# A change to a kernel

A Trainium2 kernel in Tile. Each change is traced through the code before it is run; then its result is given, and at the end why.

## The inputs

From the reference program:

~~~python
kernel_name = 'mk_conv_attn_hybrid_d2_conv_nchw128_5bd47a'
~~~

The reference program's inputs, by name, type and shape:

~~~text
x: float32 [16, 128, 64, 64]
L0_conv_W_in: float32 [128, 512]
L0_conv_conv_w: float32 [256, 4]
L0_conv_conv_b: float32 [256]
L0_conv_W_xproj: float32 [256, 40]
L0_conv_W_dt: float32 [8, 256]
L0_conv_b_dt: float32 [256]
L0_conv_A_log: float32 [256, 16]
L0_conv_D_param: float32 [256]
L0_conv_W_out: float32 [256, 128]
L1_attn_W_kv: float32 [2048, 128]
L1_attn_q_proj: float32 [8, 128]
L1_ffn_gate_w: float32 [64, 128]
L1_ffn_gate_b: float32 [64]
L1_ffn_weight1: float32 [64, 129, 512]
L1_ffn_weight2: float32 [64, 513, 128]
~~~

## The kernel

This version passes the check below. Parts that the changes do not touch are left out, as marked.

~~~python
from contextlib import ExitStack
import concourse.bass as bass
import concourse.tile as tile
from concourse import mybir
from concourse.masks import make_identity
from concourse._compat import with_exitstack
F32 = mybir.dt.float32
BF16 = mybir.dt.bfloat16
AF = mybir.ActivationFunctionType
ALU = mybir.AluOpType
PSUM = bass.MemoryType.PSUM
DRAM = bass.MemoryType.DRAM
P = 128
L = 512
NEG = -3.0e38
OFF = -1.0e30
EXP_LN = "natural_log_exp_and_others"
class InOrder:
    def __init__(self, tc, engine):
        self.tc, self.engine = tc, engine
    def __getattr__(self, name):
        f = getattr(self.engine, name)
        return lambda *args, **kw: self.tc.keep_in_program_order(f(*args, **kw))
def bc(ap, shape):
    return ap.to_broadcast(list(shape))
@with_exitstack
def conv_attn_hybrid(ctx: ExitStack, tc: tile.TileContext, x, w_in, conv_w, conv_b, w_xproj, w_dt, b_dt,
                     a_log, d_param, w_out, w_kv, q_proj, gate_w, gate_b, weight1, weight2, out):
    nc = tc.nc
    NB, C, HH, WW = x.shape
    T = HH * WW
    NBLK = T // L
    NCH = T // P
    DI = w_in.shape[1] // 2
    NH2 = DI // P
    R, N = w_dt.shape[0], a_log.shape[1]
    NX = R + 2 * N
    KC = conv_w.shape[1]
    HD = q_proj.shape[0]
    E = gate_w.shape[0]
    HID = weight1.shape[2]
    NHB = HID // P
    O = weight2.shape[2]
    GC = C // 32
# ... lines 45 to 47 left out
    dram = ctx.enter_context(tc.tile_pool(name="dram", bufs=1, space=DRAM))
    t1_d = dram.tile([NB, C, T], F32, name="t1_d")
    t2_d = dram.tile([NB, C, T], F32, name="t2_d")
    g_d = dram.tile([NB // 2, P, T], F32, name="g_d")
    o_d = dram.tile([NB, E, O], F32, name="o_d")
    const = ctx.enter_context(tc.tile_pool(name="const", bufs=1))
    ident = const.tile([P, P], F32, name="ident")
    make_identity(nc, ident)
    ones = const.tile([P, P], F32, name="ones")
    nc.gpsimd.memset(ones, 1.0)
    mean_w = const.tile([P, P], F32, name="mean_w")
    nc.gpsimd.memset(mean_w, 1.0 / C)
    eps = const.tile([P, 1], F32, name="eps")
    nc.gpsimd.memset(eps, 1e-5)
    with ExitStack() as st:
        wp = st.enter_context(tc.tile_pool(name="wp", bufs=1))
        ps = st.enter_context(tc.tile_pool(name="ps", bufs=3, space=PSUM))
        acc = st.enter_context(tc.tile_pool(name="acc", bufs=1, space=PSUM))
        yps = st.enter_context(tc.tile_pool(name="yps", bufs=1, space=PSUM))
        bps = st.enter_context(tc.tile_pool(name="bps", bufs=1, space=PSUM))
        PE, DVE, ACT, POOL, SP = (InOrder(tc, e) for e in (nc.tensor, nc.vector, nc.scalar, nc.gpsimd, nc.sync))
        cmat = wp.tile([P, P], F32, name="cmat")
        nc.vector.tensor_tensor(cmat, ident, mean_w, ALU.subtract)
        identb = wp.tile([P, P], BF16, name="identb")
        nc.vector.tensor_copy(identb, ident)
        maskb = wp.tile([P, P], BF16, name="maskb")
        gmat = wp.tile([P, P], F32, name="gmat")
# ... lines 75 to 80 left out
        wc = wp.tile([P, KC, DI], F32, name="wc")
        wz = wp.tile([P, DI], F32, name="wz")
        wx = wp.tile([P, NH2, NX], F32, name="wx")
        wdt = wp.tile([R, DI], F32, name="wdt")
        wo = wp.tile([P, NH2, C], F32, name="wo")
        a_neg = wp.tile([P, NH2, N], F32, name="a_neg")
        cb = wp.tile([P, NH2], F32, name="cb")
        bdt = wp.tile([P, NH2], F32, name="bdt")
        dpar = wp.tile([P, NH2], F32, name="dpar")
        wk = wp.tile([P, HD, P], F32, name="wk")
        wv = wp.tile([P, HD, P], F32, name="wv")
        q1 = wp.tile([P, 4, 2, 32], F32, name="q1")
        e1 = wp.tile([P, L // P * 4, 2, 32], F32, name="e1")
        lh = [wp.tile([P, L], F32, name=f"lh{u}") for u in range(2)]
        rh = wp.tile([P, 4, L], F32, name="rh")
        carry = wp.tile([P, L // P, P], F32, name="carry")
        negc = wp.tile([P, 1], F32, name="negc")
        nc.vector.memset(negc, NEG)
        nc.vector.memset(q1, 0.0)
        nc.vector.memset(e1, 0.0)
        nc.vector.memset(carry, 0.0)
        for u in range(2):
            nc.vector.memset(lh[u], 0.0)
            nc.vector.memset(lh[u][64 * u : 64 * u + 32, :], -1.0)
            nc.vector.tensor_scalar(lh[u][64 * u : 64 * u + 32, :], lh[u][64 * u : 64 * u + 32, :],
                                    ident[64 * u : 64 * u + 32, 64 * u + 4 : 64 * u + 5], None, ALU.mult)
        nc.vector.memset(rh, 0.0)
        for x in range(4):
            nc.vector.tensor_copy(rh[:, x, :], bc(ident[:, x : x + 1], [P, L]))
        for x in range(4):
            nc.vector.tensor_copy(rh[64:, x, :], bc(ident[64:, 64 + x : 65 + x], [64, L]))
# ... lines 112 to 122 left out
        with tc.tile_pool(name="prep", bufs=1) as prep:
            mask = prep.tile([P, P], F32, name="mask")
# ... lines 125 to 128 left out
            wxs = prep.tile([P, DI], F32, name="wxs")
            nc.sync.dma_start(wxs, w_in[:, :DI])
            cw = prep.tile([P, DI, KC], F32, name="cw")
# ... lines 132 to 134 left out
            qn = prep.tile([HD, P], F32, name="qn")
            nc.sync.dma_start(qn, q_proj)
            qt_ps = ps.tile([P, L], F32, tag="ps", name="qt_ps")
            nc.tensor.transpose(qt_ps[:, :HD], qn, ident[:HD, :HD])
            for g in range(2):
                nc.vector.tensor_copy(q1[:, :, g, g], qt_ps[:, 4 * g : 4 * g + 4])
            kvn = prep.tile([P, HD, 2, C], F32, name="kvn")
            nc.sync.dma_start(kvn, w_kv.rearrange("(h d two) c -> d h two c", h=HD, two=2))
            for j, dst in ((0, wk), (1, wv)):
                for g in range(HD // 4):
                    tp = ps.tile([P, 4, P], F32, tag="ps", name="kvt_ps")
# ... lines 146 to 148 left out
        xp = st.enter_context(tc.tile_pool(name="xp", bufs=1))
        xsp = st.enter_context(tc.tile_pool(name="xsp", bufs=2))
        xbp = st.enter_context(tc.tile_pool(name="xbp", bufs=2))
        mp = st.enter_context(tc.tile_pool(name="mp", bufs=2))
        m1 = st.enter_context(tc.tile_pool(name="m1", bufs=1))
        dap = st.enter_context(tc.tile_pool(name="dap", bufs=13))
        hp_ = st.enter_context(tc.tile_pool(name="hp", bufs=2))
        bcp = st.enter_context(tc.tile_pool(name="bcp", bufs=5))
        tmp = st.enter_context(tc.tile_pool(name="tmp", bufs=6))
        vp_ = st.enter_context(tc.tile_pool(name="vp", bufs=2))
        a1 = st.enter_context(tc.tile_pool(name="a1", bufs=1))
        stp = st.enter_context(tc.tile_pool(name="stp", bufs=2))
        bcd = st.enter_context(tc.tile_pool(name="bcd", bufs=3, space=DRAM))
        NK = NB * NBLK
        blocks, gn, res, att = {}, {}, {}, {}
        def load_exp():
            tc.keep_in_program_order(nc.scalar.preload_act_table_set(EXP_LN))
        def softplus(out_, in_, bias):
            ACT.activation(out_, in_, AF.Softplus, bias=bias)
        def bank(name):
            return ps.tile([P, L], F32, tag="ps", name=name)
        def short(name):
            return tmp.tile([P, L], F32, tag="tmp", name=name)
        def gn_load(b, i):
            if i == 0:
                gn[b] = dict(stats=stp.tile([P, NBLK, 6], F32, tag="stats", name="stats"))
            t = short("xs")
            SP.dma_start(t, x_f[b, :, bass.ts(i, L)])
            gn[b]["t"] = t
        def gn_stats(b, i):
            DVE.bn_stats(gn[b]["stats"][:, i, :], gn[b]["t"])
        def gn_end(b):
            mv = stp.tile([P, 2], F32, tag="mv", name="mv")
# ... lines 182 to 184 left out
            gs = stp.tile([P, 4], F32, tag="gs", name="gs")
# ... lines 186 to 195 left out
        def load_block(k):
            b, i = divmod(k, NBLK)
            t = xbp.tile([P, KC - 1 + L], F32, tag="xb", name="xb")
            if i == 0:
                POOL.memset(t[:, : KC - 1], 0.0)
                SP.dma_start(t[:, KC - 1 :], x_f[b, :, :L])
            else:
                SP.dma_start(t, x_f[b, :, i * L - (KC - 1) : (i + 1) * L])
            blocks[k] = dict(k=k, b=b, i=i, xb=t)
        def norm_block(k):
            w = blocks[k]
            t, gs = w["xb"], gn[w["b"]]["gs"]
            t = t[:, KC - 1 :] if w["i"] == 0 else t
            ACT.activation(t, t, AF.Identity, bias=gs[:, 1:2], scale=gs[:, 3:4])
        def conv(k, a):
            w = blocks[k]
            pt = w[f"xs{a}"] = bank("xs_ps")
            for t in range(KC):
                PE.matmul(pt, wc[:, t, bass.ts(a, P)], w["xb"][:, t : t + L], start=(t == 0), stop=(t == KC - 1))
        def conv_silu(k):
            w = blocks[k]
            xc = w["xc"] = mp.tile([P, NH2, L], F32, tag="xc", name="xc")
            for a in range(NH2):
                ACT.activation(xc[:, a, :], w[f"xs{a}"], AF.Silu, bias=cb[:, a : a + 1])
        def gate_silu(k):
            w = blocks[k]
            z = w["z"] = m1.tile([P, NH2, L], F32, tag="z", name="z")
            for a in range(NH2):
                pt = bank("z_ps")
                PE.matmul(pt, wz[:, bass.ts(a, P)], w["xb"][:, KC - 1 :], start=True, stop=True)
                ACT.activation(z[:, a, :], pt, AF.Silu)
        def xproj(k):
            w = blocks[k]
            pt = bank("dbl_ps")
            for a in range(NH2):
                PE.matmul(pt[:NX, :], wx[:, a, :], w["xc"][:, a, :], start=(a == 0), stop=(a == NH2 - 1))
            dbl = w["dbl"] = m1.tile([NX, L], F32, tag="dbl", name="dbl")
            ACT.copy(dbl, pt[:NX, :])
        def store_bc(k):
            w = blocks[k]
            w["bcs"] = bcd.tile([2 * N, L], F32, tag="bcs", name="bcs")
            SP.dma_start(w["bcs"], w["dbl"][R:, :])
        def delta(k):
            w = blocks[k]
            d = w["delta"] = mp.tile([P, NH2, L], F32, tag="delta", name="delta")
            for a in range(NH2):
                pt = bank("dt_ps")
                PE.matmul(pt, wdt[:, bass.ts(a, P)], w["dbl"][:R, :], start=True, stop=True)
                softplus(d[:, a, :], pt, bdt[:, a : a + 1])
        def delta_x(k):
            w = blocks[k]
            du = w["du"] = m1.tile([P, NH2, L], F32, tag="du", name="du")
            DVE.tensor_tensor(du, w["delta"], w["xc"], ALU.mult)
        def skip(k):
            xc = blocks[k]["xc"]
            for a in range(NH2):
                ACT.activation(xc[:, a, :], xc[:, a, :], AF.Copy, scale=dpar[:, a : a + 1])
        def load_bc(k, n):
            w = blocks[k]
            t = w["bc", n] = bcp.tile([P, 2, L], F32, tag="bc", name="bct")
            SP.dma_start(t, w["bcs"][n : n + N + 1 : N, :].partition_broadcast(P))
        def decay(k, n):
            w = blocks[k]
            da = w["da", n] = dap.tile([P, NH2, L], F32, tag="da", name="da")
            for a in range(NH2):
                ACT.activation(da[:, a, :], w["delta"][:, a, :], AF.Exp, scale=a_neg[:, a, n : n + 1])
        def product(k, n):
            w = blocks[k]
            bx = w["bx"] = bps.tile([P, NH2, L], F32, tag="bx", name="bx")
            DVE.tensor_tensor(bx, w["du"], bc(w["bc", n][:, 0:1, :], [P, NH2, L]), ALU.mult)
        def scan(k, n, between):
            w = blocks[k]
            b, i = w["b"], w["i"]
            if n == 0 and i == 0:
                gn[b]["state"] = stp.tile([P, N, NH2], F32, tag="state", name="state")
            bt, da, bx = w.pop(("bc", n)), w["da", n], w.pop("bx")
            h = w["h", n] = hp_.tile([P, NH2, L], F32, tag="h", name="h")
# ... lines 273 to 278 left out
        def keep_state(k, n):
            w = blocks[k]
            h = w.pop(("h", n))
            if w["i"] < NBLK - 1:
                POOL.tensor_copy(gn[w["b"]]["state"][:, n, :], h[:, :, L - 1])
        def add_y(k, n):
            w = blocks[k]
            if n < 0:
                w["y"] = yps.tile([P, L // P, DI], F32, tag="y", name="y_ps")
                src = w["xc"]
            else:
                src = w.pop(("da", n))
            for c in range(L // P):
                for a in range(NH2):
                    PE.matmul(w["y"][:, c, bass.ts(a, P)], src[:, a, bass.ts(c, P)], ident,
                              start=(n < 0 and c % 2 == 0 and a == 0), stop=(n == N - 1),
                              is_transpose=True, skip_group_check=True)
        def take_y(k):
            w = blocks[k]
            yt = w["yt"] = a1.tile([P, L // P, DI], F32, tag="wm", name="yt", bufs=2)
            for c in range(0, L // P, 2):
                ACT.copy(yt[:, c : c + 2, :], w["y"][:, c : c + 2, :])
        def turn_y(k):
            w = blocks[k]
            for a in range(NH2):
                yb = w[f"yb{a}"] = bank("yb_ps")
                for c in range(L // P):
                    PE.transpose(yb[:, bass.ts(c, P)], w["yt"][:, c, bass.ts(a, P)], ident)
        def gate(k):
            w = blocks[k]
            for a in range(NH2):
                DVE.tensor_tensor(w["z"][:, a, :], w[f"yb{a}"], w["z"][:, a, :], ALU.mult)
        def tokens_of(w):
            J = L // HH
            return res[w["b"]].rearrange("p (i j) -> p j i", j=WW)[:, w["i"] * J : (w["i"] + 1) * J, :]
        def out_proj(k):
            w = blocks[k]
            w["o"] = bank("o_ps")
            for a in range(NH2):
                PE.matmul(w["o"], wo[:, a, :], w["z"][:, a, :], start=(a == 0), stop=(a == NH2 - 1 and w["i"] == 0))
            if w["i"]:
                PE.matmul(w["o"].rearrange("p (j i) -> p j i", j=L // HH), ident, tokens_of(w), start=False, stop=True)
        def load_residual(b, part):
            if part == 0:
                res[b] = xp.tile([P, T], F32, tag="xt", name="xt")
            SP.dma_start(res[b][:, bass.ts(part, T // 4)], x_f[b, :, bass.ts(part, T // 4)])
        def store_residual(b, part):
            SP.dma_start(t1_d[b, :, bass.ts(part, T // 4)], res[b][:, bass.ts(part, T // 4)])
        def set_aside(k):
            w = blocks[k]
            o = short("o")
            ACT.copy(o, w["o"])
            w["o"] = o
        def add_aside(k):
            w = blocks.pop(k)
            xv = tokens_of(w)
            DVE.tensor_tensor(xv, xv, w["o"].rearrange("p (j i) -> p j i", j=L // HH), ALU.add)
        def put_back(k):
            w = blocks.pop(k)
            ACT.copy(tokens_of(w), w["o"].rearrange("p (j i) -> p j i", j=L // HH))
        def load_x(m):
            b, i = divmod(m, NBLK)
            s = att.setdefault(m, {})
            s["x"] = xsp.tile([P, L], F32, tag="xs1", name="xs1")
            SP.dma_start(s["x"], t1_d[b, :, bass.ts(i, L)])
        def ln_center(m):
            s = att[m]
            s["cen"] = bank("cen_ps")
            PE.matmul(s["cen"], cmat, s.pop("x"), start=True, stop=True)
        def ln_square(m):
            s = att[m]
            s["sq"] = short("sq")
            ACT.activation(s["sq"], s["cen"], AF.Square)
        def ln_var(m):
            s = att[m]
            s["var"] = bank("var_ps")
            PE.matmul(s["var"], mean_w, s.pop("sq"), start=True, stop=True)
        def ln_scale(m):
            s = att[m]
            s["rstd"] = short("rstd")
            ACT.activation(s["rstd"], s.pop("var"), AF.Ln, bias=eps)
            ACT.activation(s["rstd"], s["rstd"], AF.Exp, scale=-0.5)
        def ln_apply(m):
            s = att[m]
            s["xn"] = a1.tile([P, L], F32, tag="xn", name="xn", bufs=2)
            DVE.tensor_tensor(s["xn"], s.pop("cen"), s.pop("rstd"), ALU.mult)
        def key(m, h):
            s = att[m]
            kp = bank("k_ps")
            PE.matmul(kp, wk[:, h, :], s["xn"], start=True, stop=True)
            s["kt", h] = short("kt")
            ACT.activation(s["kt", h], kp, AF.Silu)
        def score(m, g):
            s = att[m]
            if g == 0:
                s["s"] = acc.tile([P, L], F32, tag="acc", name="s_ps")
            for j in range(4):
                PE.matmul(s["s"][32 * j : 32 * j + 32, :], q1[:, j, g, :], s.pop(("kt", 4 * g + j)),
                          start=(g == 0), stop=(g == 1))
        def score_max(m):
            b, i = divmod(m, NBLK)
            s = att[m]
            if i == 0:
                gn[b]["mx"] = stp.tile([P, 1], F32, tag="mx0", name="mx0")
                gn[b]["den"] = stp.tile([P, 1], F32, tag="den0", name="den0")
            s["e"] = a1.tile([P, L], F32, tag="e", name="e", bufs=2)
            mx = s["mx"] = a1.tile([P, L], F32, tag="mx", name="mx")
            DVE.tensor_tensor_scan(mx, bc(negc, [P, L]), s["s"], NEG if i == 0 else gn[b]["mx"], ALU.max, ALU.max)
            DVE.tensor_copy(gn[b]["mx"], mx[:, L - 1 : L])
            DVE.tensor_tensor(s["e"], s["s"], mx, ALU.subtract)
        def spread_weights(m):
            s = att[m]
            for u in range(2):
                for q in range(2):
                    r = 64 * u + 32 * q
                    SP.dma_start(lh[u][64 * u + 2 * q : 64 * u + 2 * q + 2, :], s["e"][r : r + 2, :])
        def score_exp(m):
            s = att[m]
            s["w"] = short("w")
            ACT.activation(s["w"], s["e"], AF.Exp)
        def score_sum(m):
            b, i = divmod(m, NBLK)
            s = att[m]
            DVE.tensor_tensor_scan(s["mx"], bc(ones[:, 0:1], [P, L]), s["w"], 0.0 if i == 0 else gn[b]["den"],
                                   ALU.mult, ALU.add)
            DVE.tensor_copy(gn[b]["den"], s["mx"][:, L - 1 : L])
        def turn_weights(m):
            s = att[m]
            et = bank("et_ps")
            w = s.pop("w")
            for c in range(L // P):
                PE.transpose(et[:, bass.ts(c, P)], w[:, bass.ts(c, P)], ident)
            etv = et.rearrange("p (n q) -> p n q", q=32)[:, :, 0:2]
            ACT.copy(e1.rearrange("p n g q -> p n (g q)")[:, :, 0::33], etv)
        def score_log(m):
            s = att[m]
            ACT.activation(s["mx"], s["mx"], AF.Ln)
            ACT.activation(s["e"], s["mx"], AF.Exp, scale=-1.0)
        def spread_log(m):
            s = att[m]
            mx = s.pop("mx")
            for u in range(2):
                for q in range(2):
                    r = 64 * u + 32 * q
                    SP.dma_start(rh[64 * u + 4 : 64 * u + 5, 2 * q : 2 * q + 2, :], mx[r : r + 2, :])
        def value(m, c, g):
            s = att[m]
            if g == 0:
                s["v", c] = vp_.tile([P, HD, P], F32, tag="v", name="v")
            hs = bass.ts(g, 4)
            vp = ps.tile([P, 4, P], F32, tag="ps", name="v_ps")
            PE.matmul(vp.rearrange("p h d -> p (h d)"), s["xn"][:, bass.ts(c, P)],
                      wv[:, hs, :].rearrange("p h d -> p (h d)"), start=True, stop=True)
            ACT.activation(s["v", c][:, hs, :], vp, AF.Silu)
        def weights(m, c):
            s = att[m]
            wm = s["wm", c] = a1.tile([P, 2, 2, 2, P], F32, tag="wm", name="wm", bufs=2)
            for u in range(2):
                rp = bank("w_ps")
                PE.matmul(rp, identb, bc(maskb.unsqueeze(1), [P, 4, P]), start=True, stop=False)
                PE.matmul(rp, lh[u][:, bass.ts(c, P)], rh[:, :, bass.ts(c, P)],
                          start=False, stop=True)
                ACT.activation(wm[:, u].rearrange("p q g t -> p (q g t)"), rp, AF.Exp)
        def attend(m, c):
            s = att[m]
            if c % 2 == 0:
                s["o"] = acc.tile([P, L], F32, tag="acc", name="ao_ps")
            cols, v, wm = bass.ts(c % 2, P), s.pop(("v", c)), s.pop(("wm", c))
            for h in range(HD):
                g, j = divmod(h, 4)
                PE.matmul(s["o"][:, cols], v[:, h, :], wm[:, j // 2, j % 2, g, :], start=(c % 2 == 0 and h == 0),
                          stop=(h == HD - 1), skip_group_check=True)
            cp = s["cp", c] = bank("carry_ps")
            for g in range(2):
                for j in range(4):
                    PE.matmul(cp[32 * j : 32 * j + 32, :P], e1[:, 4 * c + j, g, :], v[:, 4 * g + j, :],
                              start=(g == 0), stop=(g == 1))
        def carry_on(m, c):
            s = att[m]
            cp = s.pop(("cp", c))
            if m % NBLK == 0 and c == 0:
                DVE.tensor_copy(carry[:, 0, :], cp[:, :P])
            else:
                DVE.tensor_tensor(carry[:, c, :], carry[:, (c - 1) % 4, :], cp[:, :P], ALU.add)
        def attend_before(m, c):
            s = att[m]
            if m % NBLK or c:
                PE.matmul(s["o"][:, bass.ts(c % 2, P)], carry[:, (c - 1) % 4, :], s["e"][:, bass.ts(c, P)], start=False,
                          stop=True, skip_group_check=True)
        def finish(m, half):
            b, i = divmod(m, NBLK)
            s = att[m] if half == 0 else att.pop(m)
            xs = s["x"][:, bass.ts(half, L // 2)]
            DVE.scalar_tensor_tensor(xs, s["o"][:, : L // 2], 1.0 / HD, xs, ALU.mult, ALU.add)
            SP.dma_start(t2_d[b, :, i * L + half * (L // 2) : i * L + (half + 1) * (L // 2)], xs)
        LAG = NBLK + 1
        LEAD, LEAD_BC = 8, 3
        order = [(k, n) for k in range(NK) for n in range(N)]
        made = 0
        def decays(k, n, count, lead=LEAD):
            nonlocal made
            for _ in range(count):
                if made < len(order) and made <= k * N + n + lead and order[made][0] in blocks \
                        and "delta" in blocks[order[made][0]]:
                    decay(*order[made])
                    made += 1
# ... lines 485 to 505 left out
        for k in range(NK + LAG + 1):
# ... lines 507 to 515 left out
            def between(n):
                if n == 6 and m is not None:
                    score_sum(m)
                if n == 15 and nxt is not None:
                    delta_x(nxt)
            def beside(n):
                if n == 0:
                    if mp_ is not None:
                        attend_before(mp_, 1)
                    if prev is not None:
# ... lines 526 to 580 left out
                if n == 7:
                    if mp_ is not None:
                        attend_before(mp_, 3)
                    if nxt is not None:
                        conv(nxt, 1)
                    decays(k, n, 2)
                    if m is not None:
                        score_log(m)
                    if nxt is not None:
                        conv_silu(nxt)
                    if mp_ is not None:
                        carry_on(mp_, 3)
                if n == 8:
# ... lines 594 to 598 left out
                    if nxt is not None:
                        xproj(nxt)
                    if m is not None:
                        value(m, 0, 1)
                if n == 9:
                    if cur is not None:
# ... lines 605 to 607 left out
                if n == 10:
                    if mn is not None:
                        ln_center(mn)
                        ln_square(mn)
                    if nxt is not None:
                        delta(nxt)
                    if mn is not None:
                        ln_var(mn)
                    load_exp()
                if n == 11:
                    if mn is not None:
                        ln_scale(mn)
                if n == 12:
                    if mn is not None:
                        ln_apply(mn)
                    if m is not None:
                        weights(m, 0)
                if n == 13:
                    if i == 1 and prev is not None:
                        add_aside(prev)
                    if m is not None:
                        weights(m, 1)
                        attend(m, 0)
                        attend_before(m, 0)
                if n == 14:
                    if m is not None:
                        attend(m, 1)
                        carry_on(m, 0)
                if n == 15:
                    if stat is not None:
                        gn_stats(*stat)
                    if m is not None:
                        carry_on(m, 1)
            for n in range(N):
# ... lines 642 to 656 left out
                if n == 4 and m is not None:
                    spread_weights(m)
# ... lines 659 to 662 left out
                if n == 8 and m is not None:
                    spread_log(m)
                if n == 8 and nxt is not None:
                    store_bc(nxt)
                if n == 8 and mn is not None:
# ... lines 668 to 676 left out
    ff = ctx.enter_context(tc.tile_pool(name="ff", bufs=1))
    pooled = ff.tile([P, E, 32], F32, name="pooled")
    nc.gpsimd.memset(pooled, 0.0)
    with ExitStack() as st:
        PE, DVE, ACT, POOL, SP = (InOrder(tc, e) for e in (nc.tensor, nc.vector, nc.scalar, nc.gpsimd, nc.sync))
        CB = L // P
        NG = CB * 2
        LATE = 12
        AHEAD = 5
        xps = st.enter_context(tc.tile_pool(name="rxps", bufs=2, space=PSUM))
        lps = st.enter_context(tc.tile_pool(name="rlps", bufs=1, space=PSUM))
        sps = st.enter_context(tc.tile_pool(name="rsps", bufs=1, space=PSUM))
        acc = st.enter_context(tc.tile_pool(name="racc", bufs=1, space=PSUM))
        big = st.enter_context(tc.tile_pool(name="big", bufs=2))
        tsp = st.enter_context(tc.tile_pool(name="tsp", bufs=12))
        xnp = st.enter_context(tc.tile_pool(name="xnp", bufs=LATE + 3))
        rp_ = st.enter_context(tc.tile_pool(name="rp", bufs=2))
        def bank():
            return sps.tile([P, CB, P], F32, tag="s", name="s_ps")
        cmat = rp_.tile([P, P], F32, name="cmat2", bufs=1)
        DVE.tensor_tensor(cmat, ident, mean_w, ALU.subtract)
        gn = rp_.tile([E, C], F32, name="gn", bufs=1)
        SP.dma_start(gn, gate_w)
        gb = rp_.tile([P, 1], F32, name="gb", bufs=1)
# ... lines 701 to 704 left out
        gt = rp_.tile([P, E], F32, name="gt", bufs=1)
# ... lines 706 to 708 left out
        gtc = rp_.tile([P, E], F32, name="gtc", bufs=1)
        DVE.tensor_copy(gtc, gc_ps[:, 0, :E])
        tc.keep_in_program_order(nc.scalar.preload_act_table_set(EXP_LN))
        NIT = NB // 2 * NBLK
        blk, pair = {}, {}
        def load_tokens(it):
            p, i = divmod(it, NBLK)
            w = blk[it] = {}
            w["t"] = [tsp.tile([P, L], F32, tag="t", name="t") for _ in range(2)]
            for j in range(2):
                SP.dma_start(w["t"][j], t2_d[2 * p + j, :, bass.ts(i, L)])
        def turn(it):
            w = blk[it]
            w["x"] = xps.tile([P, CB, 2, P], F32, tag="x", name="x_ps")
            for c in range(CB):
                for j in range(2):
                    PE.transpose(w["x"][:, c, j, :], w["t"][j][:, bass.ts(c, P)], ident)
        def logits(it):
            w = blk[it]
            w["l"] = lps.tile([P, NG, E], F32, tag="l", name="l_ps")
            for c in range(CB):
                for j in range(2):
                    PE.matmul(w["l"][:, 2 * c + j, :], w["t"][j][:, bass.ts(c, P)], gtc, start=True, stop=True)
            w.pop("t")
        def stats(it):
            w = blk[it]
            s6 = rp_.tile([P, NG, 6], F32, tag="s6", name="s6")
            mv = w["mv"] = rp_.tile([P, NG, 2], F32, tag="mv2", name="mv2")
            for g in range(NG):
                DVE.bn_stats(s6[:, g, :], w["x"][:, g // 2, g % 2, :])
            for g in range(NG):
                DVE.bn_aggr(mv[:, g, :], s6[:, g, :])
        def scales(it):
            w = blk[it]
            mv = w["mv"]
            rs = w["rs"] = rp_.tile([P, NG], F32, tag="rs", name="rs", bufs=3)
            ACT.activation(rs, mv[:, :, 1], AF.Ln, bias=eps)
            ACT.activation(rs, rs, AF.Exp, scale=-0.5)
        def shifts(it):
            w = blk[it]
            nm = w["nm"] = rp_.tile([P, NG], F32, tag="nm", name="nm", bufs=3)
            DVE.scalar_tensor_tensor(nm, w.pop("mv")[:, :, 0], -1.0, w["rs"], ALU.mult, ALU.mult)
        def scale_logits(it):
            w = blk[it]
            w["ls"] = rp_.tile([P, NG, E], F32, tag="ls", name="ls")
            DVE.tensor_tensor(w["ls"], w.pop("l"), bc(w["rs"].unsqueeze(2), [P, NG, E]), ALU.mult)
        def turn_logits(it):
            p, i = divmod(it, NBLK)
            w = blk[it]
            if i == 0:
                pair[p] = dict(lg=big.tile([P, T], F32, tag="lg", name="lg"),
                               top4=rp_.tile([P, NBLK // 2, 8], F32, tag="top4", name="top4"))
            ls = w.pop("ls").rearrange("p g e -> p (g e)")
            lp = bank()
            for c in range(CB):
                PE.transpose(lp[:, c, :], ls[:, bass.ts(c, P)], ident)
            ACT.activation(pair[p]["lg"][:, bass.ts(i, L)], lp.rearrange("p c t -> p (c t)"), AF.Identity, bias=gb)
        def normed(it):
            w = blk[it]
            x, rs, nm = w.pop("x"), w.pop("rs"), w.pop("nm")
            xn = w["xn"] = xnp.tile([P, CB, 2, P], F32, tag="xn", name="xn2")
            for g in range(NG):
                ACT.activation(xn[:, g // 2, g % 2, :], x[:, g // 2, g % 2, :], AF.Identity, bias=nm[:, g : g + 1],
                               scale=rs[:, g : g + 1])
        def largest_of(it):
            p, i = divmod(it, NBLK)
            if i % 2:
                DVE.max(pair[p]["top4"][:, i // 2, :], pair[p]["lg"][:, bass.ts(i // 2, 2 * L)])
        def choose(p, part):
            w = pair[p]
            if part == 0:
                top = rp_.tile([P, 8], F32, tag="top", name="top")
                DVE.max(top, w["top4"].rearrange("p a b -> p (a b)"))
                neg = rp_.tile([P, 1], F32, tag="neg", name="neg")
                DVE.tensor_scalar(neg, top[:, 0:1], -1.0, None, ALU.mult)
                w["g"] = big.tile([P, T], F32, tag="g", name="g")
                w["den"] = rp_.tile([P, 1], F32, tag="sden", name="sden")
                ACT.activation(w["g"], w["lg"], AF.Exp, bias=neg, accum_out=w["den"])
                w["rep"] = big.tile([P, T], F32, tag="rep", name="rep", bufs=1)
# ... lines 788 to 796 left out
        def turn_chosen(it):
            p, i = divmod(it, NBLK)
            w = blk[it]
            gp = bank()
            for c in range(CB):
                PE.transpose(gp[:, c, :], pair[p]["g"][:, i * L + c * P : i * L + (c + 1) * P], ident)
            w["gt"] = rp_.tile([P, CB, P], F32, tag="gT", name="gT")
            ACT.copy(w["gt"], gp)
        def pool_chosen(it):
            p, i = divmod(it, NBLK)
            w = blk.pop(it)
            if i == 0:
                pair[p]["pl"] = acc.tile([P, L], F32, tag="pl", name="pl")
# ... lines 810 to 814 left out
            if i == NBLK - 1:
                ps = pair[p]["ps"] = rp_.tile([P, P], F32, tag="pls", name="pls")
                ACT.copy(ps, pl[:, :P])
        def turn_pooled(p):
            tp = acc.tile([P, L], F32, tag="plt", name="plt")
            PE.transpose(tp[:, :P], pair.pop(p)["ps"], ident)
            DVE.tensor_copy(pooled[:, :, 2 * p : 2 * p + 2], tp[:, :P].rearrange("p (j e) -> p e j", j=2))
# ... lines 822 to 850 left out
    with ExitStack() as st:
        ps = st.enter_context(tc.tile_pool(name="eps", bufs=2, space=PSUM))
        wpool = st.enter_context(tc.tile_pool(name="ew", bufs=4))
        ep = st.enter_context(tc.tile_pool(name="ep", bufs=1))
        hp = st.enter_context(tc.tile_pool(name="hp", bufs=2))
        EG = 4
        b1n = ep.tile([E, HID], F32, name="b1n")
        nc.sync.dma_start(b1n, weight1[:, C, :])
        b2n = ep.tile([E, O], F32, name="b2n")
        nc.sync.dma_start(b2n, weight2[:, HID, :])
        sel = ep.tile([E, E, 32], F32, name="sel")
        nc.vector.tensor_copy(sel, bc(ident[:E, :E].unsqueeze(2), [E, E, 32]))
        for e0 in range(0, E, EG):
            w1 = wpool.tile([P, EG, HID], F32, tag="w1", name="w1")
            nc.sync.dma_start(w1, weight1[e0 : e0 + EG, :C, :].rearrange("e c h -> c e h"))
            w2 = wpool.tile([P, EG, NHB, O], F32, tag="w2", name="w2")
            for e in range(EG):
                nc.sync.dma_start(w2[:, e], weight2[e0 + e, :HID, :].rearrange("(k p) o -> p k o", p=P))
            hps = ps.tile([P, HID], F32, tag="hps", name="hps")
# ... lines 870 to 874 left out
            hs = hp.tile([P, HID], F32, tag="hs", name="hs")
            nc.scalar.activation(hs, hps, AF.Gelu)
            tps = ps.tile([P, NHB, P], F32, tag="tps", name="tps")
            for k in range(NHB):
                nc.tensor.transpose(tps[:, k, :], hs[:, bass.ts(k, P)], ident)
            ht = hp.tile([P, NHB, P], F32, tag="ht", name="ht")
            nc.vector.tensor_copy(ht, tps)
            ops = ps.tile([P, O], F32, tag="ops", name="ops")
# ... lines 883 to 888 left out
            os_ = hp.tile([P, O], F32, tag="os", name="os")
# ... lines 890 to 892 left out
    with ExitStack() as st:
        ps = st.enter_context(tc.tile_pool(name="cps", bufs=4, space=PSUM))
        cp = st.enter_context(tc.tile_pool(name="cp", bufs=2))
        for pr in range(NB // 2):
            on = cp.tile([P, O], F32, tag="on", name="on")
            nc.sync.dma_start(on, o_d[2 * pr : 2 * pr + 2].rearrange("b e o -> (b e) o"))
            g = cp.tile([P, T], F32, tag="g", name="gc")
            nc.sync.dma_start(g, g_d[pr])
            for j in range(2):
                b = 2 * pr + j
                t = cp.tile([P, T], F32, tag=f"t{j}", name=f"tc{j}")
                nc.sync.dma_start(t, t2_d[b])
                rows = slice(j * E, (j + 1) * E)
                for i in range(NBLK):
                    sl = bass.ts(i, L)
                    fp = ps.tile([P, L], F32, tag="ps", name="f_ps")
# ... lines 909 to 911 left out
_INS = ["x", "L0_conv_W_in", "L0_conv_conv_w", "L0_conv_conv_b", "L0_conv_W_xproj", "L0_conv_W_dt", "L0_conv_b_dt",
        "L0_conv_A_log", "L0_conv_D_param", "L0_conv_W_out", "L1_attn_W_kv", "L1_attn_q_proj", "L1_ffn_gate_w",
        "L1_ffn_gate_b", "L1_ffn_weight1", "L1_ffn_weight2"]
def kernel(**inputs):
# ... lines 916 to 922 left out
    for name in _INS:
        a = _np.ascontiguousarray(inputs[name])
        arrays[f"in_{name}_dram"] = a
        args.append(nc.dram_tensor(f"in_{name}_dram", a.shape, _mybir.dt.from_np(a.dtype), kind="ExternalInput").ap())
    args.append(nc.dram_tensor("out_0_dram", inputs["x"].shape, _mybir.dt.float32, kind="ExternalOutput").ap())
# ... lines 928 to 932 left out
~~~

## The check

Each version is built for the chip and then run in the instruction-level simulator with its race detector on. The run must end, and the outputs must be finite and agree with the reference within bounds. A version can fail by a data race, a semaphore race, a deadlock, NaN or inf, wrong values, a read of memory that it has not written, or a refusal by the build. The simulator fills memory that was never written with NaN and refuses most reads of bytes that still belong to an earlier tile. Tile gives a tile its slot at its first write; tiles of one tag take their slots in the order in which the code first writes them, while other ready work may be reordered; a deadlock over slots is found when the kernel is built.

## Change 1, to the kernel above

~~~diff
--- before.py
+++ after.py
@@ -30,6 +30,7 @@
     NB, C, HH, WW = x.shape
     T = HH * WW
     NBLK = T // L
+    CB = L // P
     NCH = T // P
     DI = w_in.shape[1] // 2
     NH2 = DI // P
@@ -89,26 +90,36 @@
         dpar = wp.tile([P, NH2], F32, name="dpar")
         wk = wp.tile([P, HD, P], F32, name="wk")
         wv = wp.tile([P, HD, P], F32, name="wv")
-        q1 = wp.tile([P, 4, 2, 32], F32, name="q1")
-        e1 = wp.tile([P, L // P * 4, 2, 32], F32, name="e1")
-        lh = [wp.tile([P, L], F32, name=f"lh{u}") for u in range(2)]
-        rh = wp.tile([P, 4, L], F32, name="rh")
+        q1 = wp.tile([P, 4, 2, CB, 32], F32, name="q1")
+        e1 = wp.tile([P, CB * 4, 2, 32], F32, name="e1")
+        lh = [wp.tile([P, L], BF16, name=f"lh{u}") for u in range(2)]
+        rh = wp.tile([P, 4, L], BF16, name="rh")
+        off = wp.tile([P, CB], F32, name="off")
         carry = wp.tile([P, L // P, P], F32, name="carry")
         negc = wp.tile([P, 1], F32, name="negc")
+        zs = {what: [wp.tile([P, 32], F32, name=f"z_{what}{a}") for a in range(2)] for what in ("max", "sum")}
+        for z in (*zs["max"], *zs["sum"]):
+            nc.gpsimd.memset(z, 0.0)
         nc.vector.memset(negc, NEG)
         nc.vector.memset(q1, 0.0)
         nc.vector.memset(e1, 0.0)
         nc.vector.memset(carry, 0.0)
         for u in range(2):
             nc.vector.memset(lh[u], 0.0)
-            nc.vector.memset(lh[u][64 * u : 64 * u + 32, :], -1.0)
-            nc.vector.tensor_scalar(lh[u][64 * u : 64 * u + 32, :], lh[u][64 * u : 64 * u + 32, :],
-                                    ident[64 * u : 64 * u + 32, 64 * u + 4 : 64 * u + 5], None, ALU.mult)
+            nc.vector.tensor_reduce(negc, ident[:, 64 * u + 12 : 64 * u + 15], mybir.AxisListType.X, ALU.add)
+            nc.vector.tensor_scalar(lh[u], lh[u], negc, None, ALU.subtract)
         nc.vector.memset(rh, 0.0)
         for x in range(4):
-            nc.vector.tensor_copy(rh[:, x, :], bc(ident[:, x : x + 1], [P, L]))
-        for x in range(4):
-            nc.vector.tensor_copy(rh[64:, x, :], bc(ident[64:, 64 + x : 65 + x], [64, L]))
+            for u in range(2):
+                rows = slice(64 * u, 64 * u + 64)
+                nc.vector.tensor_reduce(negc[rows, :], ident[rows, 64 * u + 3 * x : 64 * u + 3 * x + 3],
+                                        mybir.AxisListType.X, ALU.add)
+            nc.vector.tensor_scalar(rh[:, x, :], rh[:, x, :], negc, None, ALU.subtract)
+        for c in range(CB):
+            nc.vector.tensor_reduce(negc, ident.rearrange("p (j r) -> p r j", r=32)[:, c : c + 6 : 5, :],
+                                    mybir.AxisListType.XY, ALU.add)
+            nc.vector.tensor_scalar(off[:, c : c + 1], negc, 1.0, -OFF, ALU.subtract, ALU.mult)
+        nc.vector.memset(negc, NEG)
         nc.sync.dma_start(wz, w_in[:, DI:])
         nc.sync.dma_start(wx, w_xproj.rearrange("(a p) j -> p a j", p=P))
         nc.sync.dma_start(wdt, w_dt)
@@ -137,7 +148,8 @@
             qt_ps = ps.tile([P, L], F32, tag="ps", name="qt_ps")
             nc.tensor.transpose(qt_ps[:, :HD], qn, ident[:HD, :HD])
             for g in range(2):
-                nc.vector.tensor_copy(q1[:, :, g, g], qt_ps[:, 4 * g : 4 * g + 4])
+                for c in range(CB):
+                    nc.vector.tensor_copy(q1[:, :, g, c, 5 * g + c], qt_ps[:, 4 * g : 4 * g + 4])
             kvn = prep.tile([P, HD, 2, C], F32, name="kvn")
             nc.sync.dma_start(kvn, w_kv.rearrange("(h d two) c -> d h two c", h=HD, two=2))
             for j, dst in ((0, wk), (1, wv)):
@@ -234,7 +246,7 @@
         def store_bc(k):
             w = blocks[k]
             w["bcs"] = bcd.tile([2 * N, L], F32, tag="bcs", name="bcs")
-            SP.dma_start(w["bcs"], w["dbl"][R:, :])
+            ACT.dma_start(w["bcs"], w["dbl"][R:, :])
         def delta(k):
             w = blocks[k]
             d = w["delta"] = mp.tile([P, NH2, L], F32, tag="delta", name="delta")
@@ -372,55 +384,86 @@
             s = att[m]
             if g == 0:
                 s["s"] = acc.tile([P, L], F32, tag="acc", name="s_ps")
-            for j in range(4):
-                PE.matmul(s["s"][32 * j : 32 * j + 32, :], q1[:, j, g, :], s.pop(("kt", 4 * g + j)),
-                          start=(g == 0), stop=(g == 1))
+            kt = [s.pop(("kt", 4 * g + j)) for j in range(4)]
+            for c in range(CB):
+                for j in range(4):
+                    PE.matmul(s["s"][32 * j : 32 * j + 32, :P], q1[:, j, g, c, :], kt[j][:, bass.ts(c, P)],
+                              start=(g == 0 and c == 0), stop=(g == 1 and c == CB - 1))
+        def from_chunks(m, what, local, first, op0, op1, data):
+            b, i = divmod(m, NBLK)
+            last = stp.tile([P, 32], F32, tag=f"last_{what}", name=f"last_{what}")
+            DVE.transpose(last, local[:, P - 32 :])
+            z = zs[what][m % 2]
+            if i == 0:
+                DVE.memset(z[:, 0:10:5], first)
+            else:
+                DVE.tensor_copy(z[:, 0:10:5], gn[b][what][:, 4:14:5])
+            gn[b][what] = z
+            for g in range(2):
+                DVE.tensor_tensor_scan(z[:, 5 * g + 1 : 5 * g + 5], bc(data[:, 0:1], [P, CB]),
+                                       last[:, 5 * g : 5 * g + 4], z[:, 5 * g : 5 * g + 1], op0, op1)
+            back = stp.tile([P, 32], F32, tag=f"back_{what}", name=f"back_{what}")
+            DVE.transpose(back, z)
+            return back[:, 31:32]
         def score_max(m):
-            b, i = divmod(m, NBLK)
-            s = att[m]
-            if i == 0:
-                gn[b]["mx"] = stp.tile([P, 1], F32, tag="mx0", name="mx0")
-                gn[b]["den"] = stp.tile([P, 1], F32, tag="den0", name="den0")
-            s["e"] = a1.tile([P, L], F32, tag="e", name="e", bufs=2)
-            mx = s["mx"] = a1.tile([P, L], F32, tag="mx", name="mx")
-            DVE.tensor_tensor_scan(mx, bc(negc, [P, L]), s["s"], NEG if i == 0 else gn[b]["mx"], ALU.max, ALU.max)
-            DVE.tensor_copy(gn[b]["mx"], mx[:, L - 1 : L])
-            DVE.tensor_tensor(s["e"], s["s"], mx, ALU.subtract)
-        def spread_weights(m):
-            s = att[m]
+            s = att[m]
+            mx = a1.tile([P, P], F32, tag="mx", name="mx")
+            DVE.tensor_tensor_scan(mx, bc(negc, [P, P]), s["s"][:, :P], NEG, ALU.max, ALU.max)
+            before = from_chunks(m, "max", mx, NEG, ALU.max, ALU.max, negc)
+            x = s["x2"] = a1.tile([P, 2, P], F32, tag="x2", name="x2")
+            DVE.scalar_tensor_tensor(x[:, 0, :], mx, before, s["s"][:, :P], ALU.max, ALU.subtract)
+        def score_exp(m):
+            s = att[m]
+            s["w"] = a1.tile([P, P], F32, tag="w", name="w")
+            ACT.activation(s["w"], s["x2"][:, 0, :], AF.Exp, scale=-1.0)
+        def score_sum(m):
+            s = att[m]
+            s["sum"] = a1.tile([P, P], F32, tag="sum", name="sum")
+            DVE.tensor_tensor_scan(s["sum"], bc(ones[:, 0:1], [P, P]), s["w"], 0.0, ALU.mult, ALU.add)
+            s["before"] = from_chunks(m, "sum", s["sum"], 0.0, ALU.mult, ALU.add, ones)
+        def turn_weights(m):
+            s = att[m]
+            et = bank("et_ps")
+            PE.transpose(et[:, :P], s.pop("w"), ident)
+            src = et[:, :P].rearrange("p (j r) -> p r j", r=32)
+            dst = e1.rearrange("p (c j) g q -> p c j g q", j=4)
+            for g in range(2):
+                ACT.copy(dst[:, :, :, g, 5 * g : 5 * g + 4],
+                         bc(src[:, 5 * g : 5 * g + 4, :].unsqueeze(3), [P, CB, 4, CB]))
+        def score_log(m):
+            s = att[m]
+            x = s["x2"]
+            ACT.activation(x[:, 1, :], s.pop("sum"), AF.Ln, bias=s.pop("before"))
+            s["parts"] = a1.tile([P, 3, 2, P], BF16, tag="parts", name="parts")
+            ACT.copy(s["parts"][:, 0], x)
+        def inverse(m):
+            s = att[m]
+            s["e"] = a1.tile([P, CB, P], F32, tag="e", name="e", bufs=2)
+            for c in range(CB):
+                ACT.activation(s["e"][:, c, :], s["x2"][:, 1, :], AF.Exp, bias=off[:, c : c + 1], scale=-1.0)
+        def split_rest(m):
+            s = att[m]
+            DVE.tensor_tensor(s["x2"], s["x2"], s["parts"][:, 0], ALU.subtract)
+        def split_second(m):
+            s = att[m]
+            ACT.copy(s["parts"][:, 1], s["x2"])
+        def split_third(m):
+            s = att[m]
+            DVE.tensor_tensor(s["parts"][:, 2], s.pop("x2"), s["parts"][:, 1], ALU.subtract)
+        def store_parts(m):
+            s = att[m]
+            s["pd"] = bcd.tile([P, 3, 2, P], BF16, tag="pd", name="pd")
+            SP.dma_start(s["pd"], s.pop("parts"))
+        def spread_parts(m):
+            s = att[m]
+            pd = s.pop("pd").rearrange("p t w s -> t w p s")
             for u in range(2):
-                for q in range(2):
-                    r = 64 * u + 32 * q
-                    SP.dma_start(lh[u][64 * u + 2 * q : 64 * u + 2 * q + 2, :], s["e"][r : r + 2, :])
-        def score_exp(m):
-            s = att[m]
-            s["w"] = short("w")
-            ACT.activation(s["w"], s["e"], AF.Exp)
-        def score_sum(m):
-            b, i = divmod(m, NBLK)
-            s = att[m]
-            DVE.tensor_tensor_scan(s["mx"], bc(ones[:, 0:1], [P, L]), s["w"], 0.0 if i == 0 else gn[b]["den"],
-                                   ALU.mult, ALU.add)
-            DVE.tensor_copy(gn[b]["den"], s["mx"][:, L - 1 : L])
-        def turn_weights(m):
-            s = att[m]
-            et = bank("et_ps")
-            w = s.pop("w")
-            for c in range(L // P):
-                PE.transpose(et[:, bass.ts(c, P)], w[:, bass.ts(c, P)], ident)
-            etv = et.rearrange("p (n q) -> p n q", q=32)[:, :, 0:2]
-            ACT.copy(e1.rearrange("p n g q -> p n (g q)")[:, :, 0::33], etv)
-        def score_log(m):
-            s = att[m]
-            ACT.activation(s["mx"], s["mx"], AF.Ln)
-            ACT.activation(s["e"], s["mx"], AF.Exp, scale=-1.0)
-        def spread_log(m):
-            s = att[m]
-            mx = s.pop("mx")
-            for u in range(2):
-                for q in range(2):
-                    r = 64 * u + 32 * q
-                    SP.dma_start(rh[64 * u + 4 : 64 * u + 5, 2 * q : 2 * q + 2, :], mx[r : r + 2, :])
+                for x in range(4):
+                    r = 64 * u + 32 * (x // 2) + 5 * (x % 2)
+                    SP.dma_start(lh[u][64 * u + 3 * x : 64 * u + 3 * x + 3, :].rearrange("t (c s) -> t c s", s=P),
+                                 pd[:, 0, r : r + CB, :])
+                    SP.dma_start(rh[64 * u + 12 : 64 * u + 15, x, :].rearrange("t (c s) -> t c s", s=P),
+                                 pd[:, 1, r : r + CB, :])
         def value(m, c, g):
             s = att[m]
             if g == 0:
@@ -463,7 +506,7 @@
         def attend_before(m, c):
             s = att[m]
             if m % NBLK or c:
-                PE.matmul(s["o"][:, bass.ts(c % 2, P)], carry[:, (c - 1) % 4, :], s["e"][:, bass.ts(c, P)], start=False,
+                PE.matmul(s["o"][:, bass.ts(c % 2, P)], carry[:, (c - 1) % 4, :], s["e"][:, c, :], start=False,
                           stop=True, skip_group_check=True)
         def finish(m, half):
             b, i = divmod(m, NBLK)
@@ -514,14 +557,21 @@
             stat = divmod(k + 1 + NBLK, NBLK)
             stat = stat if stat[0] < NB else None
             def between(n):
-                if n == 6 and m is not None:
-                    score_sum(m)
+                if m is not None:
+                    if n == 6:
+                        score_sum(m)
+                    if n == 8:
+                        split_rest(m)
+                    if n == 9:
+                        split_third(m)
                 if n == 15 and nxt is not None:
                     delta_x(nxt)
             def beside(n):
                 if n == 0:
                     if mp_ is not None:
+                        carry_on(mp_, 0)
                         attend_before(mp_, 1)
+                        carry_on(mp_, 1)
                     if prev is not None:
                         add_y(prev, N - 2)
                     if m is not None:
@@ -583,9 +633,11 @@
                         attend_before(mp_, 3)
                     if nxt is not None:
                         conv(nxt, 1)
+                    if m is not None:
+                        score_log(m)
                     decays(k, n, 2)
                     if m is not None:
-                        score_log(m)
+                        inverse(m)
                     if nxt is not None:
                         conv_silu(nxt)
                     if mp_ is not None:
@@ -598,46 +650,45 @@
                         value(m, 0, 0)
                     if nxt is not None:
                         xproj(nxt)
+                        store_bc(nxt)
                     if m is not None:
                         value(m, 0, 1)
                 if n == 9:
+                    if m is not None:
+                        split_second(m)
+                    if mn is not None:
+                        ln_center(mn)
+                        ln_square(mn)
                     if cur is not None:
                         gate_silu(cur)
                     if m is not None:
                         value(m, 1, 0), value(m, 1, 1)
                 if n == 10:
                     if mn is not None:
-                        ln_center(mn)
-                        ln_square(mn)
+                        ln_var(mn)
                     if nxt is not None:
                         delta(nxt)
-                    if mn is not None:
-                        ln_var(mn)
                     load_exp()
-                if n == 11:
                     if mn is not None:
                         ln_scale(mn)
                 if n == 12:
                     if mn is not None:
                         ln_apply(mn)
-                    if m is not None:
-                        weights(m, 0)
                 if n == 13:
                     if i == 1 and prev is not None:
                         add_aside(prev)
                     if m is not None:
+                        weights(m, 0)
                         weights(m, 1)
+                if n == 14:
+                    if m is not None:
                         attend(m, 0)
                         attend_before(m, 0)
-                if n == 14:
-                    if m is not None:
-                        attend(m, 1)
-                        carry_on(m, 0)
                 if n == 15:
                     if stat is not None:
                         gn_stats(*stat)
                     if m is not None:
-                        carry_on(m, 1)
+                        attend(m, 1)
             for n in range(N):
                 if cur is not None:
                     product(cur, n)
@@ -654,17 +705,15 @@
                     between(n)
                 if cur is not None and n >= 2:
                     add_y(cur, n - 2)
-                if n == 4 and m is not None:
-                    spread_weights(m)
                 if 6 <= n <= 9 and i == 0 and prev is not None:
                     store_residual(b - 1, n - 6)
                 if 8 <= n <= 11 and i == 1 and cur is not None:
                     load_residual(b, n - 8)
-                if n == 8 and m is not None:
-                    spread_log(m)
-                if n == 8 and nxt is not None:
-                    store_bc(nxt)
-                if n == 8 and mn is not None:
+                if n == 9 and m is not None:
+                    store_parts(m)
+                if n == 11 and m is not None:
+                    spread_parts(m)
+                if n == 7 and mn is not None:
                     load_x(mn)
                 if n == 8 and stat is not None:
                     gn_load(*stat)
@@ -679,7 +728,6 @@
     nc.gpsimd.memset(pooled, 0.0)
     with ExitStack() as st:
         PE, DVE, ACT, POOL, SP = (InOrder(tc, e) for e in (nc.tensor, nc.vector, nc.scalar, nc.gpsimd, nc.sync))
-        CB = L // P
         NG = CB * 2
         LATE = 12
         AHEAD = 5
~~~

### Trace

1. Hunks in order.
 - `CB` moves up.
 - `q1` grows to `[P,4,2,CB,32]`; `lh` and `rh` become BF16; `off` and four `zs` tiles are new; their set-up is rewritten.
 - The `q1` fill gains a chunk loop.
 - `store_bc` issues from ACT.
 - `score`, `score_max`, `score_exp`, `score_sum`, `turn_weights` and `score_log` are rewritten.
 - `from_chunks`, `inverse`, three splits, `store_parts` and `spread_parts` are new (DRAM tag `pd`).
 - `e` becomes `[P,CB,P]`.
 - `carry_on(0/1)`, `attend`, `weights(0)`, LayerNorm steps and `load_x` move.

2. Score layout. `q1[:, :, g, c, 5 * g + c]` leaves one nonzero column, so chunk c of head (g,j) lands on row 32j+5g+c: rows 0-3 for g=0, 5-8 for g=1. Does `start=(g == 0 and c == 0)` lose sums? For each j it fires once, in the first visit to quadrant j. The Trainium skill's PSUM page says the clear covers bank × written quadrants, so other j are untouched. Later matmuls add zero to other rows. All 128 rows of `[:, :P]` are written before `score_max` reads them.

3. `from_chunks`. `DVE.transpose(last, local[:, P - 32 :])` works in 32×32 blocks, so last[32j+31, r] = local[32j+r, 127]. On row 31 the scans fill z columns 1-4 and 6-9 from seeds at 0 and 5 (`0:10:5` is two columns). The next block copies `4:14:5` = columns 4 and 9, the totals. `back[:,31]` on row 32j+5g+c is z[32j+31, 5g+c], the value before chunk c. Columns 10-31 were memset. At m=0 `DVE.memset` seeds; m=1 uses the other `zs` and reads z of m=0. At the start of a batch it is seeded again. No unwritten read.

4. Unused rows: can they give NaN? Rows 10-31 have s=0, before=0, x=0, w=1, sum≥1. Row 4: mx=0, before=z column 4, x≥0, so exp is at most 1; its `before` in the sum is the whole total, which is positive. Row 9 is alike. Ln receives positive values. Chunk 0 of the first block has NEG as `before`, and max removes it.

5. Operand legality. `scalar_tensor_tensor(x, mx, before, s)` has one PSUM tensor; the scan has one too. `split_rest` and `split_third` mix F32 and BF16 in SBUF. Both inputs start at partition 0. Reductions write F32 `negc`, so no low-precision accumulation. The e1 copy has three free dims on both sides: source strides (1,32,0), destination (c, j, q). The matmul pairs BF16 `lh` with BF16 `rh`.

6. Set-up constants. `negc` from `ident[:, 64u+12:64u+15]` is 1 on rows 64u+12..14, so `0 - negc` gives -1 there in `lh[u]`. For `rh`, rows 64u+3x..+2 are -1 in block x. `off`: r = c and c+5, summed over j, gives 1 on wanted rows; (1-1)·1e30=0, otherwise -1e30. `negc` is set back to NEG before `score_max`. `lh` ranges over u and each is zeroed first.

7. Weights. `spread_parts` takes r = 64u+32(x//2)+5(x%2), which is row 32j+5g with j=2u+q and x=2q+g. Source `[3,4,128]` matches the destination `(c s)` view. The product is -x0 - x1 = s-max-ln(den), as `spread_weights`/`spread_log` gave before. Three BF16 parts keep about 24 bits.

8. Carry. `e1[s,4c+j,g,5g+q]` holds w[32j+5g+c, s] for every q, so the carry repeats over four rows. `e[:, c, :]` is nonzero only on rows 5g+c by `off`, so `attend_before` counts each head once. The scales agree.

9. Order of the splits. Does `split_third` in `between(9)` precede `split_second` in `beside(9)`? The place of `beside(n)` is left out. In the old code the tail `store_bc(nxt)` at n=8 used `w["dbl"]`, created by `xproj` in `beside(8)`, so `beside` runs before the tail. The hunk numbering puts `between(n)` directly before `add_y`, with the hidden lines ahead of both, so `beside(9)` comes first. The chain is `score_log` (beside 7), `split_rest` (8), `split_second` (beside 9), `split_third` (9), `store_parts` (tail 9), `spread_parts` (11), `weights` (13). `inverse` reads x2 before `split_rest` overwrites it.

10. `load_x` at n=7 with xsp bufs=2. `finish(mp_,1)` must follow `attend_before(mp_,3)` at 7, perhaps at 8. Would x of m, x of mp_ and x of mn be three live tiles? `ln_center` does `s.pop("x")`, while `finish` reads `s["x"]`, so a second, hidden `load_x` serves the residual. The first x of m therefore died at `ln_center` an iteration earlier. At n=7 the live ones are the residual x of mp_ and x of mn: two, unless the hidden reload for m falls before it. A reload for m that early is unsupported. The DRAM read of block 0 at n=7 follows `store_residual` part 0 at n=6.

11. PSUM slots, ps bufs=3. `carry_ps` 0 (n=14) and 1 (n=15) stay live until `carry_on` at next n=0, which opens `beside(0)`. Nothing printed at 14-15 takes a further bank; `gn_end` is partly hidden, and one slot remains. In n=9 cen stays, leaving two for z and v, each freed by ACT. In n=10 cen and var stay, and the two dt banks use the third in turn: softplus of bank 0 precedes on ACT and does not wait for var. No cycle. `acc` keeps its order: attend(m,0) at 14, after `finish`.

12. Other slots. wm(0), wm(1) at n=13 take both slots of tag "wm"; attend at 14 and 15 frees them, before `take_y` next iteration. v(0), v(1) likewise fill vp. The four `kt` are read in one `score` call, as before. `w`, `x2`, `parts`, `sum` (bufs=1) each end in the iteration that writes them. carry[0] is rewritten at n=0, before `attend_before(mp_,1)` reads it.

13. ACT-issued `store_bc`. It follows `ACT.copy(dbl)`. A DMA waits by semaphore for that copy, and Tile tracks the DRAM tile for `load_bc`. It comes earlier than before, so `w["bcs"]` exists in time.

14. Space per partition: q1 +3072, lh -2048, rh -4096, zs +512, off +16, mx -1536, x2 +1024, w +512, sum +512, parts +1536, last/back +1024, less tiny tiles. Roughly +0.5 KiB; the total cannot be formed.

15. Weighing. No certain fault was found. The riskiest new access is `split_third` reading `parts[:, 1]`, closed by `beside` preceding `between`; next is the slot count of `load_x`, closed by `s.pop("x")`. Remaining risk lies in hidden slot orders and space. A pass is forecast.

Verdict before the run: it passes the check (chance of passing: 77 in 100).

### Result

The version passed the check. It also gave the right result on a Trainium2 chip.

## Why change 1 passed

A near version read memory that it had not written, or went out of bounds:

~~~text
RuntimeError: Attempt to read data for sbuf tensor z_max_4075 (id: 601) accessed memory that's partially uninitialized
~~~

From that version to this one:

~~~diff
--- before.py
+++ after.py
@@ -98,4 +98,7 @@
         carry = wp.tile([P, L // P, P], F32, name="carry")
         negc = wp.tile([P, 1], F32, name="negc")
+        zs = {what: [wp.tile([P, 32], F32, name=f"z_{what}{a}") for a in range(2)] for what in ("max", "sum")}
+        for z in (*zs["max"], *zs["sum"]):
+            nc.gpsimd.memset(z, 0.0)
         nc.vector.memset(negc, NEG)
         nc.vector.memset(q1, 0.0)
@@ -391,5 +394,5 @@
             last = stp.tile([P, 32], F32, tag=f"last_{what}", name=f"last_{what}")
             DVE.transpose(last, local[:, P - 32 :])
-            z = stp.tile([P, 32], F32, tag=f"z_{what}", name=f"z_{what}")
+            z = zs[what][m % 2]
             if i == 0:
                 DVE.memset(z[:, 0:10:5], first)
~~~

The place most easily broken is the full-width transpose in `from_chunks`. `DVE.transpose(back, z)` reads all 32 columns of `z`. The function itself fills only ten: the seeds at columns 0 and 5 through `z[:, 0:10:5]`, and columns 1-4 and 6-9 through the two scans. Columns 10-31, 22 of them, are written only by `nc.gpsimd.memset(z, 0.0)`, once, on the four tiles of `zs`.

In the near version `z` was a new `stp.tile` at every call. Nothing wrote columns 10-31, and the message names exactly that: `z_max_4075` "accessed memory that's partially uninitialized". `max` comes first because `score_max` precedes `score_sum`.

Keeping the tiles persistent needs one more property. A block with i > 0 reads columns 4 and 9 of the previous block's tile. `zs[what][m % 2]` picks the other tile, so m's writes do not touch it before it is read. Every later call rewrites columns 0-9 only, so the zeros in 10-31 last.

The rule comes from the check and its message: every byte a DVE instruction such as this transpose reads must have been written, even where only `back[:, 31:32]` is used afterwards. The pass on the chip is a run. What the near version would do on a chip is not run.

The trace in hindsight. The forecast was right. Step 3 decided it: it listed columns 0, 5, 1-4 and 6-9, added "Columns 10-31 were memset", and found the read of the previous block in the other `zs` tile. Step 4 added that the spare rows stay finite. The byte terms of step 14 sum to +528, as stated.

Step 9 rests on left-out lines: the printed code shows `beside` before the loop's tail, not before `between`; the pass supports the order it assumed. Step 10 inferred a hidden second `load_x`, and steps 11 and 12 rested on partly hidden slot orders. The pass settles that no slot cycle arises and that the space suffices. Step 15 ranked `split_third` above the padding of `z`, where the near version failed.

To carry over. When a small tile is filled by strided or narrow writes and then read whole, as by a 32×32 block transpose, count the columns written against the columns read. If a one-time memset covers the rest, check that the tile is persistent and that the alternation keeps the previous block's values until they are read.
